# A change to a kernel

A Trainium2 kernel in raw Bass. Each change is traced through the code before it is run; then its result is given, and at the end why.

## The inputs

The reference program's inputs, by name, type and shape:

~~~text
x: float32 [32, 128, 128]
ctx_1024: float32 [32, 128, 128]
mask_1_bf0: bool [1]
mask_BxS2_fk0: float32 [32, 128]
L0_xattn_Wq: float32 [128, 128]
L0_xattn_Wk: float32 [128, 128]
L0_xattn_Wv: float32 [128, 128]
L0_xattn_Wo: float32 [128, 128]
L0_ffn_g1: float32 [128]
L0_ffn_be1: float32 [128]
L0_ffn_mix_w: float32 [128, 128]
L0_ffn_mix_b: float32 [128]
L0_ffn_g2: float32 [128]
L0_ffn_be2: float32 [128]
L0_ffn_router_w: float32 [128, 8]
L0_ffn_w1: float32 [8, 128, 512]
L0_ffn_b1: float32 [8, 512]
L0_ffn_w2: float32 [8, 512, 128]
L0_ffn_b2: float32 [8, 128]
L1_xattn_Wq: float32 [128, 128]
L1_xattn_Wk: float32 [128, 128]
L1_xattn_Wv: float32 [128, 128]
L1_xattn_Wo: float32 [128, 128]
L1_ffn_w1: float32 [512, 128]
L1_ffn_b1: float32 [512]
L1_ffn_w2: float32 [128, 512]
L1_ffn_b2: float32 [128]
L2_xattn_Wq: float32 [128, 128]
L2_xattn_bq: float32 [128]
L2_xattn_Wk: float32 [8, 128]
L2_xattn_bk: float32 [8]
L2_xattn_Wv: float32 [8, 128]
L2_xattn_bv: float32 [8]
L2_xattn_Wo: float32 [128, 128]
L2_xattn_bo: float32 [128]
L2_ffn_m1: float32 [128, 64]
L2_ffn_m2: float32 [64, 8, 64]
L2_ffn_mb: float32 [8, 64]
L2_ffn_w1: float32 [128, 8, 64]
L2_ffn_w2: float32 [64, 8, 128]
L2_ffn_b2: float32 [128]
L3_xattn_w_input: float32 [1, 128]
L3_xattn_dot_scale: float32 [128]
L3_ffn_Wg: float32 [8, 128]
L3_ffn_W1: float32 [8, 128, 512]
L3_ffn_W2: float32 [8, 256, 128]
~~~

## The kernel

This version passes the check below. Parts that the changes do not touch are left out, as marked.

~~~python
import concourse.bass as bass
from concourse import mybir
from contextlib import ExitStack
F32 = mybir.dt.float32
F32R = mybir.dt.float32r
BF16 = mybir.dt.bfloat16
F16 = mybir.dt.float16
FP8 = mybir.dt.float8e4
U32 = mybir.dt.uint32
ALU = mybir.AluOpType
ACT = mybir.ActivationFunctionType
AX = mybir.AxisListType
NB = 32
S = 128
D = 128
TOK = NB * S
GB = 4
GT = GB * S
HALF = GT // 2
NG = NB // GB
# ... lines 21 to 26 left out
LN_EPS = 1e-5
START = 1
CAPACITY = TOK * 2 * 5 // 4 // 8
class Steps:
    def __init__(self, eng, sem):
        self.eng, self.sem, self.base, self.n = eng, sem, 0, 0
    def start(self, base):
        self.base, self.n = base, 0
    def did(self, ins):
        ins.then_inc(self.sem, 1)
        self.n += 1
    def wait(self):
        self.eng.wait_ge(self.sem, self.base + self.n)
    def link(self, ins):
        self.did(ins)
        self.wait()
class Core:
    pass
def end_stage(nc, sems):
    nc.clear_and_free_semaphores(sems)
    nc.all_engine_barrier()
def multi_head_attention(nc, core, name, wq, wk, wv, wo, rope=False, shared_kv=None,
                         load_rest=None, experts=None):
    kd = DH if shared_kv else D
    kheads = 1 if shared_kv else NH
    if rope:
        K1, K2, X, Q1, Q2, V = range(6)
        PLACE = {V: 0, K1: 1, K2: 2, X: 3, Q1: 4, Q2: 5}
# ... lines 55 to 63 stand in the diff
    dve_steps = 2 * (GB * 4 + GB + (2 if rope else 0) + (GB if shared_kv else 0))
    CREDIT = 2
    ctx = ExitStack()
    with ctx:
        def sb(what, shape, dt):
            return ctx.enter_context(nc.sbuf_tensor(f"{name}_{what}", shape, dt))
        def pb(what, dt=F32):
            return ctx.enter_context(nc.psum_tensor(f"{name}_{what}", [128, 2048 // mybir.dt.size(dt)], dt))
        sems = []
        def sem(what):
            sems.append(nc.alloc_semaphore(name=f"{name}_{what}"))
            return sems[-1]
        q_stack = [sb(f"q_stack{i}", [WITH_MAX, NH, HALF], BF16) for i in range(4)]
        k_stack = [sb(f"k_stack{i}", [WITH_MAX, kheads, HALF], BF16) for i in range(4)]
        ctxT = [sb(f"ctxT{i}", [D, GT], F32) for i in range(2)]
        v_pad = [sb(f"v_pad{i}", [S, GB, kheads, VW], F32) for i in range(2)]
        probsT = [sb(f"probsT{i}", [S, NH, S], F32) for i in range(2)]
        k_f = sb("k_f", [kd, GT], F32)
        q_f = sb("q_f", [D, GT], F32)
        raw = [sb(f"raw{i}", [D, 1, 512], F32) for i in range(2)] if experts else None
        rot_f = sb("rot_f", [D, GT], F32) if rope else None
        k_parts = sb("k_parts", [kd, 3, GT], BF16)
        q_parts = sb("q_parts", [D, 3, GT], BF16)
        split_r = sb("split_r", [D, GT], F32)
        stats = sb("stats", [S, GB, 6], F32)
        mv = sb("mv", [S, GB, 2], F32)
        rstd = sb("rstd", [S, GB], F32)
        xn = sb("xn", [S, GB, D], F32)
# ... lines 92 to 111 left out
        mt_copied = sem("mt_copied")
        max_loaded = [sem(f"max_loaded{i}") for i in range(2)]
# ... lines 114 to 123 left out
        x_added = sem("x_added")
# ... lines 125 to 143 left out
        PIECES = 16
        def loop_of(eng):
            return eng.Fori(0, NG // 2)
        block = ctx.enter_context(nc.Block())
        @block.sync
        def _(sp):
            def load_ctx(g, p, at):
                if not (isinstance(g, int) and g < 2):
                    sp.wait_ge(prep_ready, U * (g - 1))
                sp.dma_start(ctxT[p][:, :], core.ctxT_dram[:, bass.ds(at * GT, GT)]).then_inc(ctx_loaded[p], 16)
            def store(g, p, parts, dram, split, written, again):
                sp.wait_ge(split, g + 1)
                for half in range(2):
                    to = dram[p][half].rearrange("i r t -> r i t")
                    now = parts[:, :, half * HALF:(half + 1) * HALF]
                    sp.dma_start(to[:, 0:3, :], now).then_inc(written, 16)
                    if again:
                        sp.dma_start(to[:, 3:5, :], now[:, 0:2, :]).then_inc(written, 16)
            def stack_half(g, p, half):
                slot = 2 * p + half
                if not (isinstance(g, int) and g < 2):
                    sp.wait_ge(pv_done, CREDIT + GB * g - 6 + 2 * half)
                for dest, dram, heads, step, written in ((k_stack[slot], core.k_scratch[kd], kheads, 0, kw_done),
                                                         (q_stack[slot], core.q_scratch, NH, 1, qw_done)):
                    core.settle(sp)
                    sp.wait_ge(written, 32 * (1 + step) * (g + 1))
                    rows = dram[p][half].rearrange("i (d h) t -> (i d) (h t)", h=heads)
                    span = rows.shape[1]
                    three = bass.AP(tensor=rows.tensor, offset=rows.offset,
                                    ap=[[span, 3 * DH], [step * DH * span, 3], [1, span]])
                    if isinstance(g, int) and g == 0 and half == 0 and step == 0:
                        sp.wait_ge(ones_done, 4)
                    sp.dma_start(dest[0:COMBO, :, :].rearrange("r h t -> r (h t)"), three)\
                        .then_inc(stack_loaded[slot], 16)
            def fetch(e, p):
                if experts:
                    if not isinstance(e, int):
                        sp.wait_ge(raw_split, e - 1)
                    sp.dma_start(raw[p][:, :, :], experts[0][:, bass.ds(e, 1), :]).then_inc(raw_loaded[p], 16)
            def prep(g, p, nxt):
# ... lines 184 to 190 stand in the diff
            prep(1, 1, 2)
            if load_rest:
                load_rest(sp)
            fetch(0, 0)
            fetch(1, 1)
            with sp.Fori(0, NG // 2 - 1) as it:
                for gg in range(2):
                    g = it * 2 + gg + 2
                    prep(g, gg, core.wrapped(it * 2 + gg + 3))
                    fetch(g, gg)
            prep(NG, 0, 1)
            sp.wait_ge(ctx_loaded[1], 16 * (NG // 2 + 1))
        def split_rest(eng, own, src, parts, rows, g, use, lead, done):
            eng.wait_ge(lead, g + 1)
            eng.wait_ge(prep_free, U * g + use + 1)
            core.settle(eng)
            own.link(eng.tensor_tensor(split_r[0:rows, :], src[:, :], parts[:, 0, :], ALU.subtract))
            core.settle(eng)
            own.link(eng.tensor_copy(parts[:, 1, :], split_r[0:rows, :]))
            core.settle(eng)
            eng.tensor_tensor(parts[:, 2, :], split_r[0:rows, :], parts[:, 1, :], ALU.subtract).then_inc(done, 1)
            eng.wait_ge(done, g + 1)
            core.settle(eng)
        def values(eng, g, p):
            eng.wait_ge(prep_ready, U * g + V + 1)
            if isinstance(g, int) and g == 0:
                eng.wait_ge(fill_done, 2)
            else:
# ... lines 219 to 221 left out
            dst = v_pad[p][:, :, :, 0:DH]
            if shared_kv:
                ins = eng.tensor_tensor(dst[:, :, 0, :], src[:, :, 0, :],
                                        shared_kv[2][:, None, :].to_broadcast([S, GB, DH]), ALU.add)
            else:
                ins = eng.copy(dst, src)
            ins.then_inc(prep_free, 1)
        def may_overwrite(eng, g, split, written, copies):
            if not (isinstance(g, int) and g == 0):
                eng.wait_ge(split, g)
                eng.wait_ge(written, 32 * copies * g)
                core.settle(eng)
        @block.gpsimd
        def _(pool):
            own = Steps(pool, pool_own)
            for n, t in enumerate(k_stack):
                pool.memset(t[64:WITH_MAX, :, :], 1.0).then_inc(ones_done, 1)
                pool.wait_ge(ones_done, n + 1)
            for t in v_pad:
                own.did(pool.memset(t[:, :, :, :], 0.0))
            own.wait()
            for t in v_pad:
                pool.memset(t[:, :, :, DH:DH + 1], 1.0).then_inc(fill_done, 1)
            def inverse_deviation(g):
                pool.wait_ge(stats_done, g + 1)
                core.settle(pool)
                own.link(pool.tensor_scalar(rstd[:, :], mv[:, :, 1], LN_EPS, None, ALU.add))
                pool.tensor_tensor(rstd[:, :], rstd[:, :], core.minus_half[:, 0:GB], ALU.pow)\
# ... lines 250 to 255 stand in the diff
            split_rest(pool, own, q_f, q_parts, D, 1, QL, q_lead, q_split)
            first = own.n
            steps = 1 + 2 * 2 + (experts is not None)
# ... lines 259 to 267 stand in the diff
                        pool.wait_ge(raw_loaded[gg], 16 * (it + 1))
                        core.settle(pool)
                        own.link(pool.tensor_copy(lead, raw[gg][:, :, :]))
                        core.settle(pool)
                        pool.tensor_tensor(rest, raw[gg][:, :, :], lead.bitcast(F32), ALU.subtract)\
                            .then_inc(raw_split, 1)
                    assert own.n == steps
        @block.scalar
        def _(act):
            scale = float(DH) ** -0.5
            def take_x(g):
                act.wait_ge(prep_ready, U * g + X + 1)
                if not (isinstance(g, int) and g == 0):
                    act.wait_ge(prep_ready, U * (g - 1) + QL + 1)
                act.copy(xnT[:, :], prep_bank[:, :]).then_inc(prep_free, 1)
            def copy_max(b, q):
                act.wait_ge(mt_ready, b + 1)
                act.copy(max_partsT[q % 2][:, :], wo_bank16[0:96, 0:S]).then_inc(mt_copied, 1)
                act.wait_ge(mt_copied, b + 1)
                at = (q % 2) * S
                act.dma_start(q_stack[q // 2 % 4][COMBO:WITH_MAX, :, at:at + S],
                              max_partsT[q % 2][0:3 * NH, :])\
                    .then_inc(max_loaded[q % 2], 16)
            def exps(b, n, c):
                act.wait_ge(st_ready, 4 * b + c + 1)
                if c == 0:
                    act.wait_ge(pv_done, b + CREDIT - 1)
                act.activation(probsT[n % 2][:, c * HQ:(c + 1) * HQ, :], st_bank[c % 2][:, :].rearrange(
# ... lines 296 to 299 left out
                act.copy(out_nT[:, :], t_bank[:, 0:S]).then_inc(ot1_copied, 1)
            def copy_outT(b):
                act.wait_ge(pv_done, b + CREDIT)
                act.wait_ge(t4_ready, START + b)
                act.copy(outT[:, :, :].rearrange("p a q -> p (a q)"), pv_bank[:, :]).then_inc(ot_copied, 1)
            def take_projection(g, use, dst, parts, rows, bias, split, written, copies, lead):
                act.wait_ge(prep_ready, U * g + use + 1)
                core.settle(act)
                may_overwrite(act, g, split, written, copies)
                for to, done in ((dst[:, :], lead), (parts[:, 0, :], prep_free)):
                    if shared_kv:
                        ins = act.activation(to, prep_bank[0:rows, :], ACT.Identity, bias=bias)
                    else:
                        ins = act.copy(to, prep_bank[0:rows, :])
                    ins.then_inc(done, 1)
            def take(use, g, p):
                if use == X:
                    take_x(g)
                elif use == V and not shared_kv:
                    values(act, g, p)
                elif not rope and use == K1:
                    take_projection(g, K1, k_f, k_parts, kd, shared_kv and shared_kv[1], k_split, kw_done, 1, k_lead)
                elif not rope and use == Q1:
                    take_projection(g, Q1, q_f, q_parts, D, shared_kv and shared_kv[0], q_split, qw_done, 2, q_lead)
            act.sem_inc(exp_done, CREDIT)
            act.sem_inc(ot1_copied, START)
            for g in range(2):
# ... lines 327 to 350 stand in the diff
            own.did(dve.memset(max_parts[:, :], 0.0))
            dve.sem_inc(x_added, START)
            dve.memset(pv_bank[:, :], 1.0).then_inc(pv_done, CREDIT)
            own.wait()
            def statistics(at):
                for j in range(GB):
                    own.did(dve.bn_stats(stats[:, j, :], core.x_tile(at * GB + j)))
                own.wait()
                core.settle(dve)
                for j in range(GB):
                    last = dve.bn_aggr(mv[:, j, :], stats[:, j, :])
                last.then_inc(stats_done, 1)
            def normalise(g, at):
                dve.wait_ge(rstd_done, g + 1)
                dve.wait_ge(stats_done, g + 1)
                if not (isinstance(g, int) and g == 0):
                    dve.wait_ge(prep_ready, U * (g - 1) + X + 1)
                for j in range(GB):
                    last = dve.tensor_scalar(xn[:, j, :], core.x_tile(at * GB + j), mv[:, j, 0:1],
                                             rstd[:, j:j + 1], ALU.subtract, ALU.mult)
                last.then_inc(xn_done, 1)
            def rotate(g, use, dst, parts, split, written, copies, lead):
                first = use in (K1, Q1)
                table, into = (core.rope_cos, dst) if first else (core.rope_sin, rot_f)
                dve.wait_ge(prep_ready, U * g + use + 1)
                if first:
                    may_overwrite(dve, g, split, written, copies)
# ... lines 378 to 385 left out
            def prep(use, g, p):
                if use == V and shared_kv:
                    values(dve, g, p)
                elif rope and use in (K1, K2):
                    rotate(g, use, k_f, k_parts, k_split, kw_done, 1, k_lead)
                elif rope and use in (Q1, Q2):
                    rotate(g, use, q_f, q_parts, q_split, qw_done, 2, q_lead)
            def row_max(b, c):
                dve.wait_ge(s_ready, 4 * b + c + 1)
                dve.tensor_reduce(neg_max[:, c * HQ:(c + 1) * HQ], s_bank[c % 2][:, :].rearrange(
                    "q (a k) -> q a k", a=HQ), AX.X, ALU.max, negate=True).then_inc(max_done, 1)
            def split_max(b):
                dve.wait_ge(max_done, 4 * (b + 1))
                if not (isinstance(b, int) and b == 0):
                    dve.wait_ge(mt_ready, b)
                own.link(dve.tensor_copy(max_parts[:, 0:NH], neg_max[:, :]))
                own.link(dve.tensor_tensor(max_r[:, :], neg_max[:, :], max_parts[:, 0:NH], ALU.subtract))
                own.link(dve.tensor_copy(max_parts[:, NH:2 * NH], max_r[:, :]))
                dve.tensor_tensor(max_parts[:, 2 * NH:3 * NH], max_r[:, :], max_parts[:, NH:2 * NH],
                                  ALU.subtract).then_inc(m_split, 1)
                dve.wait_ge(m_split, b + 1)
            def divide(b):
                dve.wait_ge(t4_ready, START + b + 1)
                dve.wait_ge(t1_ready, START + b)
                out = t_bank[:, :].rearrange("q (c a v) -> q c a v", a=HQ, c=4)
                sums = rsum[:, :].rearrange("q (c a) -> q c a", c=4)
                own.link(dve.reciprocal(sums, out[:, :, :, DH]))
                dve.tensor_tensor(out_n[:, :].rearrange("q (c a d) -> q c a d", c=4, a=HQ), out[:, :, :, 0:DH],
                                  sums[:, :, :, None].to_broadcast([S, 4, HQ, DH]), ALU.mult).then_inc(o_norm, 1)
            def add_bias(b):
                if shared_kv:
                    own.did(dve.tensor_tensor(core.x_tile(b - 1), core.x_tile(b - 1), shared_kv[3], ALU.add))
            def add_x(b):
                if shared_kv:
                    own.wait()
                dve.wait_ge(wo_ready, START + b + 1)
                dve.tensor_tensor(core.x_tile(b - 1), core.x_tile(b - 1), wo_bank[:, 0:D], ALU.add)\
                    .then_inc(x_added, 1)
            for g in range(2):
                statistics(g)
                normalise(g, g)
                for use in range(U - g):
                    prep(use, g, g)
                    if use == KL and g == 0:
# ... lines 430 to 436 stand in the diff
            head = own.n
            with loop_of(dve) as it:
# ... lines 439 to 463 stand in the diff
            add_bias(NB)
            add_x(NB)
        @block.tensor
        def _(pe):
            def scores(b, n, c):
                slot, at = n // 2 % 4, (n % 2) * S
                if c == 0 and n % 2 == 0:
                    rounds = 1 + n // (2 * GB) + (0 if isinstance(b, int) else scores.it)
                    pe.wait_ge(stack_loaded[slot], STACKED * rounds)
                if not (isinstance(b, int) and b == 0 and c < 2):
                    pe.wait_ge(max_done, 4 * b + c - 1)
                for a in range(HQ):
                    h = c * HQ + a
                    last = pe.matmul(s_bank[c % 2][:, a * S:(a + 1) * S], q_stack[slot][0:COMBO, h, at:at + S],
                                     k_stack[slot][0:COMBO, h % kheads, at:at + S], start=True, stop=True)
                last.then_inc(s_ready, 1)
            def scoresT(b, n, c):
                pe.wait_ge(exp_done, 4 * b + c - 1 + CREDIT)
                if c == 0:
                    pe.wait_ge(max_loaded[n % 2], PIECES * (4 * scores.it + n // 2 + 1))
                slot, at = n // 2 % 4, (n % 2) * S
                for a in range(HQ):
                    h = c * HQ + a
                    last = pe.matmul(st_bank[c % 2][:, a * S:(a + 1) * S], k_stack[slot][:, h % kheads, at:at + S],
                                     q_stack[slot][:, h, at:at + S], start=True, stop=True)
                last.then_inc(st_ready, 1)
            def probs_v(b, n, c):
                pe.wait_ge(exp_done, 4 * b + c + 1 + CREDIT)
                if c == 0:
                    pe.wait_ge(ot_copied, b + 1)
                p = n // GB % 2
                for a in range(HQ):
                    h = c * HQ + a
                    last = pe.matmul(pv_bank[a * VW:(a + 1) * VW, c * S:(c + 1) * S],
                                     v_pad[p][:, n % GB, h % kheads, :], probsT[n % 2][:, h, :], start=True, stop=True)
                if c == 3:
# ... lines 500 to 507 stand in the diff
                pe.wait_ge(ot1_copied, START + b)
                for a in range(HQ):
                    last = pe.transpose(t_bank[:, a * S:(a + 1) * S], outT[:, a, :], core.ident[:, :])
                last.then_inc(t4_ready, 1)
            def transpose_out(b):
                pe.wait_ge(o_norm, b + 1)
                pe.transpose(t_bank[:, 0:S], out_n[:, :], core.ident[:, :]).then_inc(t1_ready, 1)
            def project_out(b):
                pe.wait_ge(ot1_copied, START + b + 1)
# ... lines 517 to 523 stand in the diff
                    pe.wait_ge(prep_free, U * g + use)
                if use == K1:
                    pe.wait_ge(ctx_loaded[p], 16 * rounds)
                if use in (K1, K2) and use is not None:
                    w = wk[0] if use == K1 else wk[1]
                    ins = pe.matmul(prep_bank[0:kd, :], w, ctxT[p][:, :], start=True, stop=True)
                elif use == X:
                    pe.wait_ge(xn_done, g + 1)
                    for j in range(GB):
                        ins = pe.transpose(prep_bank[:, j * S:(j + 1) * S], xn[:, j, :], core.ident[:, :])
                elif use == V:
                    for j in range(GB):
                        ins = pe.matmul(prep_bank[:, j * D:(j + 1) * D], ctxT[p][:, j * S:(j + 1) * S], wv,
                                        start=True, stop=True)
                else:
                    w = wq[0] if use == Q1 else wq[1]
                    ins = pe.matmul(prep_bank[:, :], w, xnT[:, :], start=True, stop=True)
                ins.then_inc(prep_ready, 1)
            for started in (t4_ready, t1_ready, wo_ready):
                pe.sem_inc(started, START)
            for g in range(2):
                for use in range(U - g):
                    prep(g, g, 1, use)
            for c in range(4):
                scores(0, 0, c)
# ... lines 549 to 580 stand in the diff
    end_stage(nc, sems)
class Norm:
    def __init__(self, core, sb, sem, own, per_group=1):
        self.core, self.own, self.per = core, own, per_group
        self.stats = sb("stats", [S, GB, 6], F32)
        self.mv = sb("mv", [S, GB, 2], F32)
        self.rstd = sb("rstd", [S, GB], F32)
        self.stats_done = sem("stats_done")
        self.rstd_done = sem("rstd_done")
    def statistics(self, dve, tiles):
        for j in range(GB):
            self.own.did(dve.bn_stats(self.stats[:, j, :], tiles[j]))
        self.own.wait()
        self.core.settle(dve)
        for j in range(GB):
            last = dve.bn_aggr(self.mv[:, j, :], self.stats[:, j, :])
        last.then_inc(self.stats_done, 1)
    def inverse_root(self, pool, own, k):
        pool.wait_ge(self.stats_done, k + 1)
        self.core.settle(pool)
        own.link(pool.tensor_scalar(self.rstd[:, :], self.mv[:, :, 1], LN_EPS, None, ALU.add))
        pool.tensor_tensor(self.rstd[:, :], self.rstd[:, :], self.core.minus_half[:, 0:GB], ALU.pow)\
            .then_inc(self.rstd_done, 1)
    def apply(self, dve, k, tiles, outs):
        dve.wait_ge(self.rstd_done, k + 1)
        dve.wait_ge(self.stats_done, k + 1)
        for j in range(GB):
            last = dve.tensor_scalar(outs[j], tiles[j], self.mv[:, j, 0:1], self.rstd[:, j:j + 1],
# ... lines 609 to 620 left out
def first(g):
    return isinstance(g, int) and g == 0
def quantised_ffn(nc, core, name, w1T, b1, wq, bq):
    FC = 4
    ctx = ExitStack()
    with ctx:
# ... lines 627 to 639 left out
        x_added = sem("x_added")
# ... lines 641 to 646 left out
        def _(pool):
# ... lines 648 to 650 left out
            with pool.Fori(0, NG) as g:
# ... lines 652 to 654 left out
        def _(dve):
            own_d.eng = dve
            dve.sem_inc(x_added, START)
            def front(g, at):
                tiles = [core.x_tile(at * GB + j) for j in range(GB)]
                norm.statistics(dve, tiles)
# ... lines 661 to 665 left out
            with dve.Fori(0, NG) as g:
# ... lines 667 to 672 left out
                dve.tensor_tensor(x4, x4, y16[:, :, :].rearrange("t b d -> t (b d)"), ALU.add)\
                    .then_inc(x_added, 1)
                assert own_d.n == PER
        @block.scalar
        def _(act):
            def copy_xT(g, p):
                act.wait_ge(t_ready, g + 1)
                if not (isinstance(g, int) and g < 2):
# ... lines 681 to 683 left out
            with act.Fori(0, NG // 2) as it:
# ... lines 685 to 697 left out
        def _(pe):
# ... lines 699 to 709 left out
            with pe.Fori(0, NG // 2) as it:
                for p in range(2):
# ... lines 712 to 720 left out
                    pe.wait_ge(x_added, START + g)
# ... lines 722 to 728 left out
def chosen_unit_ffn(nc, core, name, m1, m2b, w1, w2, b2, to_clear):
# ... lines 730 to 734 left out
    with ctx:
# ... lines 736 to 766 left out
        x_added = sem("x_added")
# ... lines 768 to 782 left out
        def _(pool):
# ... lines 784 to 791 left out
            with pool.Fori(0, NG) as g:
# ... lines 793 to 798 left out
        def _(dve):
# ... lines 800 to 802 left out
            def statistics(at):
                norm.statistics(dve, [core.x_tile(at * GB + j) for j in range(GB)])
            def normalise(g, at):
                if not first(g):
                    dve.wait_ge(t_ready, g)
                norm.apply(dve, g, [core.x_tile(at * GB + j) for j in range(GB)],
                           [xn[:, j, :] for j in range(GB)]).then_inc(xn_done, 1)
            def mark(b, q):
# ... lines 811 to 813 left out
                dve.tensor_reduce(top[q][:, :], blocks(l_bank[q]), AX.X, ALU.max).then_inc(top_red, 1)
# ... lines 815 to 823 left out
            def add_x(b):
                dve.wait_ge(y_ready, CREDIT + b)
                dve.tensor_tensor(core.x_tile(b - 1), core.x_tile(b - 1), y_bank[:, 0:D], ALU.add).then_inc(x_added, 1)
            for g in range(2):
                statistics(g)
                normalise(g, g)
            mark(0, 0)
            head = own_d.n
            with dve.Fori(0, NG) as g:
                own_d.start(head + GB * g)
                for n in range(GB):
# ... lines 835 to 840 left out
                    if n == 2:
                        statistics(core.wrapped(g + 2))
                    if n == 3:
                        normalise(g + 2, core.wrapped(g + 2))
            add_x(NB)
        @block.scalar
        def _(act):
            def copy_xT(g, p):
                act.wait_ge(t_ready, g + 1)
                if not (isinstance(g, int) and g < 2):
                    act.wait_ge(m_ready, GB * (g - 1))
                act.copy(xnT[p][:, :], t_bank[:, :]).then_inc(t_copied, 1)
            def copy_lr(g, p):
                act.wait_ge(lr_ready, g + 1)
                if not (isinstance(g, int) and g < 2):
# ... lines 856 to 871 left out
            with act.Fori(0, NG // 2) as it:
# ... lines 873 to 881 left out
        def _(pe):
# ... lines 883 to 892 left out
            def logits(b, n, g):
# ... lines 894 to 896 left out
                if not (isinstance(b, int) and b < 2):
# ... lines 898 to 920 left out
            def result(b, q):
                pe.wait_ge(h_done, START + b + 1)
                pe.wait_ge(x_added, b + 1)
# ... lines 924 to 937 left out
            with pe.Fori(0, NG // 2) as it:
# ... lines 939 to 950 left out
def one_head_attention(nc, core, name, w_in, dot_scale):
    ctx = ExitStack()
    with ctx:
# ... lines 954 to 960 left out
        loaded = [sem(f"loaded{i}") for i in range(2)]
# ... lines 962 to 980 left out
        x_added = sem("x_added")
# ... lines 982 to 986 left out
        def _(sp):
            def load(p, at):
                sp.dma_start(ctxT[p][:, :], core.ctxT_dram[:, bass.ds(at * GT, GT)]).then_inc(loaded[p], 16)
                sp.dma_start(mask[p][:, :], core.mask_dram[bass.ds(at, 1), :].to_broadcast([S, GT])).then_inc(loaded[p], 16)
# ... lines 991 to 996 left out
            with sp.Fori(0, NG // 2 - 1) as it:
# ... lines 998 to 1002 left out
            sp.wait_ge(att_done, NG - 1)
            load(0, 0)
        @block.gpsimd
        def _(pool):
# ... lines 1007 to 1009 left out
            with pool.Fori(0, NG) as g:
# ... lines 1011 to 1013 left out
        def _(dve):
            own_d.eng = dve
            dve.sem_inc(x_added, START)
            def statistics(at):
                norm.statistics(dve, [core.x_tile(at * GB + j) for j in range(GB)])
            def normalise(g, at):
                if not first(g):
                    dve.wait_ge(t_ready, g)
                norm.apply(dve, g, [core.x_tile(at * GB + j) for j in range(GB)],
                           [xn[:, j, :] for j in range(GB)]).then_inc(xn_done, 1)
            def masked(g, p, rounds):
                dve.wait_ge(loaded[p], 32 * rounds)
                dve.wait_ge(a_ready, g + 1)
                if not (isinstance(g, int) and g < 2):
# ... lines 1028 to 1031 left out
                dve.tensor_reduce(neg_max[p][:, :], att[p][:, :, :], AX.X, ALU.max, negate=True).then_inc(max_done, 1)
            for g in range(2):
                statistics(g)
                normalise(g, g)
            masked(0, 0, 1)
            statistics(2)
            normalise(2, 2)
            head = own_d.n
            with dve.Fori(0, NG // 2) as it:
                for p in range(2):
# ... lines 1042 to 1044 left out
                    statistics(core.wrapped(g + 3))
                    dve.wait_ge(exp_done, GB * (g + 2))
                    own_d.link(dve.reciprocal(rsum[:, :], sums[p][:, :]))
                    normalise(g + 3, core.wrapped(g + 3))
# ... lines 1049 to 1052 left out
                    last.then_inc(x_added, 1)
        @block.scalar
        def _(act):
# ... lines 1056 to 1062 left out
            def exps(g, p):
                act.wait_ge(max_done, g + 1)
                if not (isinstance(g, int) and g < 2):
                    act.wait_ge(p_ready, START + g - 1)
                    act.wait_ge(x_added, START + g - 1)
# ... lines 1068 to 1075 left out
            with act.Fori(0, NG // 2) as it:
# ... lines 1077 to 1084 left out
        def _(pe):
# ... lines 1086 to 1092 left out
            def logits(g, p, rounds):
                pe.wait_ge(loaded[p], 32 * rounds)
# ... lines 1095 to 1103 left out
            def output(g, p, it):
# ... lines 1105 to 1112 left out
                pe.wait_ge(x_added, START + g)
# ... lines 1114 to 1122 left out
            with pe.Fori(0, NG // 2) as it:
# ... lines 1124 to 1128 left out
def expert_ffn(nc, core, name, w1_lead, w1_rest, w2_dram, b1, router_w, dense=None, capacity=None):
# ... lines 1130 to 1134 left out
    with ctx:
# ... lines 1136 to 1157 left out
        if capacity:
            chosen16 = sb("chosen16", [S, GB, NE], BF16)
            place = sb("place", [S, GB, NE])
            counts = sb("counts", [S, GB, NE])
            before = sb("before", [S, GB + 1, NE])
# ... lines 1163 to 1207 left out
        def _(pool):
# ... lines 1209 to 1217 left out
            with pool.Fori(0, NG // 2) as it:
                for gg in range(2):
                    g = it * 2 + gg
# ... lines 1221 to 1223 left out
                    split_r(g + 1, 1 - gg)
        @block.vector
        def _(dve):
# ... lines 1227 to 1230 left out
            def step_n(g, at, p):
                tiles = [core.x_tile(at * GB + j) for j in range(GB)]
                norm.statistics(dve, tiles)
                own.did(norm.apply(dve, g * LN, tiles, rows(xh)))
                own.wait()
                norm.statistics(dve, rows(xh))
# ... lines 1237 to 1241 left out
            def step_mix(g, at, p):
# ... lines 1243 to 1250 left out
                norm.statistics(dve, rows(x1))
            def step_r(g, at, p):
# ... lines 1253 to 1256 left out
                else:
                    tiles = [core.x_tile(at * GB + j) for j in range(GB)]
                    norm.statistics(dve, tiles)
# ... lines 1260 to 1278 left out
            def step_logits(g, at, p):
                dve.wait_ge(l_ready, g + 1)
                logits = r_bank[:, 0:GB * NE].rearrange("t (b e) -> t b e", b=GB)
                if dense:
                    own.link(dve.tensor_reduce(lmax[:, :], logits, AX.X, ALU.max))
# ... lines 1284 to 1288 left out
            def step_gates(g, at, p):
                dve.wait_ge(e_done, g + 1)
                if dense:
                    own.link(dve.tensor_reduce(psum_[:, :], pr[:, :, :], AX.X, ALU.add))
# ... lines 1293 to 1296 left out
                    if not (isinstance(g, int) and g < 2):
# ... lines 1298 to 1311 left out
            def step_capacity(g, at, p):
# ... lines 1313 to 1321 left out
                own.link(dve.tensor_tensor(place[:, :, :], both[:, 0, :, :], before[:, 0:GB, :], ALU.add))
                if not (isinstance(g, int) and g < 2):
                    dve.wait_ge(y_added, CREDIT + NE * (g - 1))
                dve.scalar_tensor_tensor(gates[p][:, :, :], place[:, :, :], float(capacity), pr[:, :, :],
# ... lines 1326 to 1346 left out
            def gate_values(i, e):
                if not (isinstance(i, int) and i < 2):
# ... lines 1349 to 1361 left out
            with dve.Fori(0, NG // 2) as it:
                own.start(head + it * core.moe_steps(dense) * 2)
                for gg in range(2):
                    g = it * 2 + gg
                    for e in range(NE):
                        if capacity:
                            gate_values(g * NE + e + 1, gg * NE + e + 1)
                        if dense and e == 0:
                            step_b2(g, g, gg)
                        for s in D_STEPS.get(e, []):
                            steps[s](g + 1, g + 1, 1 - gg)
                        add_expert(g, e, gg)
                assert own.n == core.moe_steps(dense) * 2, (own.n, head)
        @block.scalar
        def _(act):
# ... lines 1377 to 1379 left out
            def step_r(g, p):
                act.wait_ge(r_ready, g + 1)
                if not (isinstance(g, int) and g < 2):
# ... lines 1383 to 1396 left out
            def activate(i, e):
                for f in range(FC):
                    act.wait_ge(h_ready, START + HC * i + f + 1)
                    if dense:
                        if f == 0 and not (isinstance(i, int) and i < 2):
# ... lines 1402 to 1413 left out
            with act.Fori(0, NG // 2) as it:
                for gg in range(2):
                    g = it * 2 + gg
                    for e in range(NE):
                        activate(g * NE + e + 1, gg * NE + e + 1)
                        for s in A_STEPS.get(e, []):
                            steps[s](g + 1, 1 - gg)
        @block.tensor
        def _(pe):
# ... lines 1423 to 1501 left out
            with pe.Fori(0, NG // 2) as it:
                for gg in range(2):
                    g = it * 2 + gg
                    for e in range(NE):
                        hidden.group = g + (e + 1) // NE
                        hidden(g * NE + e + 1, gg * NE + e + 1, (gg + (e + 1) // NE) % 2)
                        if dense and e == 0:
                            step_b2(g, gg)
                        result(g, e)
                        for s in T_STEPS.get(e, []):
                            steps[s](g + 1, 1 - gg)
    end_stage(nc, sem.all)
def capacity_ffn(nc, core, name, w1_lead, w1_rest, w2_dram, router_w, capacity, slots_in, slots_out, out):
    NE, FC = 8, w2_dram.shape[2]
    RT = 8
    NR = NB // RT
# ... lines 1518 to 1525 left out
    with ctx:
        sb, pb, sem = names(nc, ctx, name)
        w2 = sb("w2", [128, NE, FC, D])
        stats = sb("stats", [S, NB, 6])
        mv = sb("mv", [S, NB, 2])
        rstd = sb("rstd", [S, NB])
        xn = sb("xn", [S, NB, D])
# ... lines 1533 to 1540 left out
        place = sb("place", [S, RT, NE])
# ... lines 1542 to 1546 left out
        index = sb("index", [S, 2, 2, NB], U32)
        diff = [sb(f"diff{i}", [S, RT]) for i in range(2)]
        share = sb("share", [S, 2, RT])
        gates = sb("gates", [S, 2, NB])
# ... lines 1551 to 1587 left out
        x_added = sem("x_added")
# ... lines 1589 to 1594 left out
        def _(sp):
# ... lines 1596 to 1603 left out
            sp.wait_ge(scattered, 16 * 2 * NB)
# ... lines 1605 to 1610 left out
            for g in range(NG):
                sp.wait_ge(x_added, GB * (g + 1))
                sp.dma_start(out_rows[:, g * GB:(g + 1) * GB, :],
                             core.x_group(g).rearrange("t (b d) -> t b d", b=GB)).then_inc(out_stored, 16)
            sp.wait_ge(out_stored, 16 * NG)
        @block.gpsimd
        def _(pool):
# ... lines 1618 to 1635 left out
            for b in range(NB):
                if b >= RING:
                    pool.wait_ge(x_added, b - RING + 1)
# ... lines 1639 to 1644 left out
        def _(dve):
# ... lines 1646 to 1648 left out
            def statistics(c):
                for b in range(c * RT, (c + 1) * RT):
                    own.did(dve.bn_stats(stats[:, b, :], core.x_tile(b)))
                own.wait()
                core.settle(dve)
                for b in range(c * RT, (c + 1) * RT):
                    last = dve.bn_aggr(mv[:, b, :], stats[:, b, :])
                last.then_inc(stats_done, 1)
            def normalise(c):
                dve.wait_ge(rstd_done, c + 1)
                for b in range(c * RT, (c + 1) * RT):
                    last = dve.tensor_scalar(xn[:, b, :], core.x_tile(b), mv[:, b, 0:1], rstd[:, b:b + 1],
                                             ALU.subtract, ALU.mult)
                    if b % GB == GB - 1:
                        last.then_inc(xn_done, 1)
            def choose(c):
# ... lines 1665 to 1667 left out
                for k, left in enumerate((logits, rest_l[:, :, :])):
                    own.link(dve.tensor_reduce(top[:, k, :], left, AX.X, ALU.max))
# ... lines 1670 to 1672 left out
                    own.link(dve.tensor_reduce(best[:, k, :], mark[:, :, :], AX.X, ALU.min))
# ... lines 1674 to 1681 left out
            def locate(c):
# ... lines 1683 to 1685 left out
                own.did(dve.tensor_tensor(place[:, :, :], earlier[:, 0:RT, :],
# ... lines 1687 to 1690 left out
                own.link(dve.tensor_tensor(placed[:, :, :, :], pick[c % 2][:, :, :, :],
                                           place[:, None, :, :].to_broadcast([S, 2, RT, NE]), ALU.mult))
                own.link(dve.tensor_reduce(slot[:, :, :], placed[:, :, :, :], AX.X, ALU.add))
# ... lines 1694 to 1710 left out
            statistics(0)
            statistics(1)
            normalise(0)
            normalise(1)
            choose(0)
            statistics(2)
            statistics(3)
            locate(0)
            normalise(2)
            choose(1)
            locate(1)
            normalise(3)
# ... lines 1723 to 1744 left out
            for b in range(NB):
                dve.wait_ge(gathered[b % RING], 32 * (b // RING + 1))
                for k in range(2):
# ... lines 1748 to 1751 left out
                    else:
                        ins.then_inc(x_added, 1)
        @block.scalar
        def _(act):
# ... lines 1756 to 1767 left out
            for c in range(NR):
                exponent(c)
                if 2 * c + 5 < NG:
# ... lines 1771 to 1799 left out
        def _(pe):
# ... lines 1801 to 1807 left out
            def logits(g):
                c, half = g // 2, g % 2
# ... lines 1810 to 1812 left out
                for j in range(GB):
                    at = (half * GB + j) * NE
# ... lines 1815 to 1835 left out
            def turn_slots(u):
# ... lines 1837 to 1839 left out
                else:
                    pe.wait_ge(t_copied, NG)
# ... lines 1842 to 1879 left out
def program(nc, ap, out, stages=range(8)):
    core = Core()
    ctx = ExitStack()
    with ctx:
# ... lines 1884 to 1887 left out
        x_sb = sb("x_sb", [S, (1 + NB + GB) * D])
        x_all = x_sb[:, D:(1 + NB) * D].rearrange("t (b d) -> t b d", d=D)
        core.x_tile = lambda b: x_sb[:, bass.ds((b + 1) * D, D)]
        core.wrapped = lambda g: g % NG
        core.x_group = lambda g: x_sb[:, bass.ds(g * GT + D, GT)]
        core.moe_steps = lambda dense: 37 if dense else 31
        settled = ctx.enter_context(nc.semaphore("settled"))
        core.settle = lambda eng: eng.sem_inc(settled, 1)
        core.ctxT_dram, core.ctx_dram, core.mask_dram = ap["ctxT"], ap["ctx"], ap["mask"]
        core.q_scratch = [dram(f"q_scratch{i}", (2, 5, D, HALF), BF16) for i in range(2)]
        core.k_scratch = {n: [dram(f"k_scratch{n}_{i}", (2, 3, n, HALF), BF16) for i in range(2)] for n in (D, DH)}
        slots_in, slots_out = (dram(what, (8 * CAPACITY, D), F32) for what in ("slots_in", "slots_out"))
        core.ident = sb("ident", [128, 128])
        core.ident16 = sb("ident16", [128, 128], BF16)
        core.rope_cos = sb("rope_cos", [D, S])
        core.rope_sin = sb("rope_sin", [D, S])
        core.minus_half = sb("minus_half", [128, 2 * GB])
        core.ones_row = sb("ones_row", [1, S])
        core.iota8 = sb("iota8", [S, 8])
        core.earlier = sb("earlier", [S, S], BF16)
        wide_earlier = sb("wide_earlier", [S, S])
        core.ones16 = sb("ones16", [S, S], BF16)
        core.first_tie = sb("first_tie", [128, 128], BF16)
# ... lines 1911 to 1957 left out
        with nc.Block() as block:
# ... lines 1959 to 1967 left out
            def _(pool):
                pool.memset(x_sb[:, 0:D], 0.0)
                pool.memset(x_sb[:, (1 + NB) * D:], 0.0)
# ... lines 1971 to 2011 left out
def shape_constants():
# ... lines 2013 to 2018 left out
    half = 4
# ... lines 2020 to 2023 left out
    c["rope_cos"] = np.ascontiguousarray(cos[:, d % half].T).astype(np.float32)
    c["rope_sin"] = np.ascontiguousarray((sin[:, d % half] * np.where(d < half, -1.0, 1.0)).T).astype(np.float32)
# ... lines 2026 to 2084 left out
~~~

## The check

Each version is built for the chip and then run in the instruction-level simulator with its race detector on. The run must end, and the outputs must be finite and agree with the reference within bounds. A version can fail by a data race, a semaphore race, a deadlock, NaN or inf, wrong values, a read of memory that it has not written, or a refusal by the build. The simulator fills memory that was never written with NaN and refuses most reads of bytes that still belong to an earlier tile.

## Change 1, to the kernel above

~~~diff
--- before.py
+++ after.py
@@ -55,9 +55,10 @@
     else:
         K1, X, Q1, V = range(4)
         K2 = Q2 = None
-        PLACE = {V: 0, K1: 1, X: 3, Q1: 4}
+        PLACE = {V: 0, K1: 1, X: 2, Q1: 3}
     U = V + 1
-    STATISTICS, NORMALISE = 0, 2
+    PLACES = 3
+    STATISTICS, NORMALISE = 9, 11
     def uses_at(place, g):
         return [(use, g + (1 if use == V else 2)) for use, at in PLACE.items() if at == place]
     QL, KL = (Q2, K2) if rope else (Q1, K1)
@@ -184,7 +185,7 @@
                 load_ctx(g + 1, 1 - p, nxt)
                 store(g, p, k_parts, core.k_scratch[kd], k_split, kw_done, False)
                 store(g, p, q_parts, core.q_scratch, q_split, qw_done, True)
-                for half in range(1 if isinstance(g, int) and g == NG else 2):
+                for half in range(2):
                     stack_half(g, p, half)
             load_ctx(0, 0, 0)
             prep(0, 0, 1)
@@ -250,6 +251,7 @@
                     .then_inc(rstd_done, 1)
             inverse_deviation(0)
             inverse_deviation(1)
+            inverse_deviation(2)
             pool.wait_ge(q_split, 1)
             core.settle(pool)
             split_rest(pool, own, k_f, k_parts, kd, 1, KL, k_lead, k_split)
@@ -259,9 +261,9 @@
             with loop_of(pool) as it:
                 for gg in range(2):
                     own.start(first + (it * 2 + gg) * steps)
-                    inverse_deviation(it * 2 + gg + 2)
                     split_rest(pool, own, k_f, k_parts, kd, it * 2 + gg + 2, KL, k_lead, k_split)
                     split_rest(pool, own, q_f, q_parts, D, it * 2 + gg + 2, QL, q_lead, q_split)
+                    inverse_deviation(it * 2 + gg + 3)
                     if experts:
                         e = it * 2 + gg
                         lead, rest = (t[:, bass.ds(e, 1), :] for t in experts[1:])
@@ -327,24 +329,27 @@
                 for use in range(U - g):
                     take(use, g, g)
             copy_max(0, 0)
+            copy_max(1, 1)
             with loop_of(act) as it:
                 for n in range(2 * GB):
                     b = it * (2 * GB) + n
                     def place(j):
-                        for use, g in uses_at(2 * (n % GB) + j, it * 2 + n // GB):
+                        for use, g in uses_at(PLACES * (n % GB) + j, it * 2 + n // GB):
                             take(use, g, (n // GB + (1 if use == V else 2)) % 2)
                     copy_outT(b)
                     exps(b, n, 0)
-                    copy_max(b + 1, n + 1)
                     exps(b, n, 1)
+                    copy_max(b + 2, n + 2)
                     place(0)
                     exps(b, n, 2)
                     copy_out(b)
                     exps(b, n, 3)
                     place(1)
+                    place(2)
             copy_outT(NB)
             copy_out(NB)
-            act.wait_ge(max_loaded[0], PIECES * (NB // 2 + 1))
+            for loaded in max_loaded:
+                act.wait_ge(loaded, PIECES * (NB // 2 + 1))
         @block.vector
         def _(dve):
             own = Steps(dve, dve_own)
@@ -430,7 +435,9 @@
                         split_rest(dve, own, k_f, k_parts, kd, g, KL, k_lead, k_split)
                     if use == QL and g == 0:
                         split_rest(dve, own, q_f, q_parts, D, g, QL, q_lead, q_split)
-            for b in range(2):
+            statistics(2)
+            normalise(2, 2)
+            for b in range(3):
                 for c in range(4):
                     row_max(b, c)
                 split_max(b)
@@ -439,25 +446,26 @@
                 own.start(head + it * dve_steps)
                 for n in range(2 * GB):
                     b = it * (2 * GB) + n
-                    ahead = it * 2 + n // GB + 2
+                    ahead = it * 2 + n // GB + 3
                     def place(j):
-                        at = 2 * (n % GB) + j
+                        at = PLACES * (n % GB) + j
                         if at == STATISTICS:
                             statistics(core.wrapped(ahead))
                         if at == NORMALISE:
                             normalise(ahead, core.wrapped(ahead))
                         for use, g in uses_at(at, it * 2 + n // GB):
                             prep(use, g, (n // GB + (1 if use == V else 2)) % 2)
-                    row_max(b + 2, 0)
-                    row_max(b + 2, 1)
+                    row_max(b + 3, 0)
+                    row_max(b + 3, 1)
                     divide(b)
                     add_bias(b)
                     place(0)
-                    row_max(b + 2, 2)
-                    row_max(b + 2, 3)
+                    row_max(b + 3, 2)
+                    row_max(b + 3, 3)
                     add_x(b)
-                    split_max(b + 2)
+                    split_max(b + 3)
                     place(1)
+                    place(2)
             assert own.n == dve_steps, own.n
             own.start(head + dve_steps * (NG // 2))
             divide(NB)
@@ -500,8 +508,10 @@
                     last.then_inc(pv_done, 1)
             def transpose_max(b):
                 pe.wait_ge(m_split, b + 1)
-                if not (isinstance(b, int) and b == 0):
-                    pe.wait_ge(x_added, START + b - 1)
+                if not isinstance(b, int):
+                    pe.wait_ge(x_added, START + b - 2)
+                elif b == 1:
+                    pe.wait_ge(mt_copied, 1)
                 pe.transpose(wo_bank16[0:96, 0:S], max_parts[:, :], core.ident16[:, :]).then_inc(mt_ready, 1)
             def transpose_outT(b):
                 pe.wait_ge(ot_copied, b + 1)
@@ -517,7 +527,7 @@
                 if isinstance(b, int) and b == NB:
                     pe.wait_ge(x_added, START + b)
                 else:
-                    pe.wait_ge(mt_copied, b + 2)
+                    pe.wait_ge(mt_copied, b + 3)
                 pe.matmul(wo_bank[:, 0:D], out_nT[:, :], wo, start=True, stop=True).then_inc(wo_ready, 1)
             def prep(g, p, rounds, use):
                 if not (isinstance(g, int) and U * g + use == 0):
@@ -549,32 +559,36 @@
             for c in range(4):
                 scores(1, 1, c)
             transpose_max(0)
+            for c in range(4):
+                scores(2, 2, c)
+            transpose_max(1)
             with loop_of(pe) as it:
                 for n in range(2 * GB):
                     b = it * (2 * GB) + n
                     scores.it = it
                     def place(j):
-                        for use, g in uses_at(2 * (n % GB) + j, it * 2 + n // GB):
+                        for use, g in uses_at(PLACES * (n % GB) + j, it * 2 + n // GB):
                             ahead = n // GB + (1 if use == V else 2)
                             prep(g, ahead % 2, it + 1 + ahead // 2, use)
                     scoresT(b, n, 0)
-                    scores(b + 2, n + 2, 0)
-                    transpose_max(b + 1)
+                    scores(b + 3, n + 3, 0)
+                    transpose_max(b + 2)
                     scoresT(b, n, 1)
                     transpose_outT(b)
-                    scores(b + 2, n + 2, 1)
+                    scores(b + 3, n + 3, 1)
                     place(0)
                     scoresT(b, n, 2)
-                    scores(b + 2, n + 2, 2)
+                    scores(b + 3, n + 3, 2)
                     probs_v(b, n, 0)
                     probs_v(b, n, 1)
                     transpose_out(b)
                     scoresT(b, n, 3)
-                    scores(b + 2, n + 2, 3)
+                    scores(b + 3, n + 3, 3)
                     place(1)
                     project_out(b)
                     probs_v(b, n, 2)
                     probs_v(b, n, 3)
+                    place(2)
             transpose_outT(NB)
             transpose_out(NB)
             project_out(NB)
~~~

### Trace

1. The hunks, in order.
 - `PLACE` without rope moves X to 2 and Q1 to 3. `PLACES = 3`, statistics at place 9, normalise at place 11.
 - sync: `prep(NG)` now calls `stack_half` for both halves (`stack_loaded[1]`).
 - gpsimd: `inverse_deviation(2)` is added up front. In the loop it becomes g+3, after both splits (`rstd`, `stats_done`).
 - scalar: `copy_max(1, 1)` is added before the loop, and b+2 is copied in the loop after exps c=1 (`max_partsT`, `max_loaded`, `wo_bank16`). Both `max_loaded` are awaited at the end.
 - vector: statistics and normalise of group 2 and maxima of three batches come up front, then b+3 in the loop.
 - tensor: scores run three ahead and `transpose_max` two ahead. The wait of `transpose_max` becomes `x_added >= START + b - 2`, with `mt_copied >= 1` for b == 1. `project_out` waits `mt_copied >= b + 3`. Scores of batch 2 and `transpose_max(1)` join the prologue, and a third place is added.

2. Stack slots. Does a deeper lookahead read a slot too early? A slot holds two batches, so four slots hold eight. `stack_half(g)` waits `pv_done >= CREDIT + 4g - 6 + 2*half`, so batches through 4g-7+2*half are finished, which are exactly the old occupants. Scores at n+3 = 10 use slot 1 with rounds 2+it. In the last trip (it=3) that is 5 rounds, and groups 0, 2, 4, 6, 8 give five loads because half 1 of NG is now loaded. In the next trip n+3 = 3 uses slot 1, already awaited at n+3 = 10 (trip 0: by prologue `scores(2, 2, 0)`). The reads are covered.

3. Group statistics. Counts: groups 0, 1, 2 up front plus ahead = 3..10 give 11. The last Pool call is `inverse_deviation(10)`, which needs `stats_done >= 11`. `normalise(g+3)` at place 11 waits `prep_ready >= U*(g+2)+X+1`, issued by PE at place 3 or 2 of group g, so `xn` is free. `rstd` is rewritten only after `stats_done`, which vector raises after the previous normalise in its FIFO queue. In the prologue, `normalise(2)` needs X of group 1, which `range(U - g)` includes.

4. Can Pool block the others? `inverse_deviation(2)` waits `stats_done >= 3`. Vector reaches `statistics(2)` after its group 0 and 1 preps, and those printed need only `k_split >= 1` and `q_split >= 1`, raised by vector's own `split_rest`. In the loop, Pool makes both splits of g+2 before waiting on statistics of g+3, and raw pieces follow. SP's fetch of e waits `raw_split >= e - 1`, that is Pool iteration e-2, whose statistics vector reaches in group e-2. No cycle appears.

5. The third place. PE's K2 prep waits for K1's `prep_free`, which vector gives in `place(1)` after `add_x(b)` and `split_max(b+3)`. PE has already issued `project_out(b)`, all scores of b+3 and `transpose_max(b+2)`. ACT's `place(0)` needs V, prepared by PE after `scoresT(b, n, 1)`. These meet in order.

6. `max_partsT[q % 2]`. `copy_max(b + 2)` rewrites the buffer that the DMA of batch b reads. ACT has passed `exps(b, n, 0)`, which needs `st_ready >= 4b+1`. PE's `scoresT(b, n, 0)` had waited `max_loaded[n % 2]` for batch b. The DMA is complete, and the next increment on that semaphore cannot precede the wait. Final counts are 17 on each parity (0..32 even, 1..33 odd), matching `NB // 2 + 1`.

7. `max_parts`. `split_max(b+3)` waits `mt_ready >= b+3`, meaning `transpose_max(b+2)` has read it. In the prologue, `split_max(2)` waits `mt_ready >= 2`, met by `transpose_max(1)`. The operand is protected.

8. `wo_bank16`, middle trip. Does `transpose_max(b+2)` overwrite before `copy_max(b+1)` has read? It waits `x_added >= START + b`, so `add_x(b-1)` is done, hence `project_out(b-1)`, which waited `mt_copied >= b+2`, that is `copy_max(b+1)`. For b=1: `x_added >= START+1` gives `project_out(0)`, which waited `mt_copied >= 3`. The chain holds from b=1.

9. `wo_bank16`, first trips. `transpose_max(0)` has no predecessor. `transpose_max(1)` waits `mt_copied >= 1`, after `copy_max(0)`. In the loop at b=0, `transpose_max(2)` has a loop expression as argument, so it takes `not isinstance(b, int)` and waits `x_added >= START + 0`. That is met at once by `dve.sem_inc(x_added, START)`; no `project_out` precedes it. Its other wait is `m_split >= 3`.

10. Does something else put `copy_max(1, 1)` before that write? PE between `transpose_max(1)` and `transpose_max(2)` issues `scoresT(0, 0, 0)` and `scores(3, 3, 0)`.
 - The first waits `exp_done >= CREDIT - 1` (= 1), given by `act.sem_inc(exp_done, CREDIT)` at the start, and `max_loaded[0] >= 16`, which is the DMA of `copy_max(0)`, issued before `copy_max(1)`.
 - The second skips `stack_loaded` (n=3 is odd) and waits `max_done >= 11`, from vector's batch 2.
 - `m_split >= 3` comes from `split_max(2)`, which needs `mt_ready >= 2` from PE itself, not the ACT copy.
 - `mt_copied >= 2` is waited by nobody on this path; `project_out(0)` asks for 3, but later.
 - `exps(0, 0, 0)` would follow the copy on ACT, yet its effect is first needed at later `scoresT`/`probs_v`.

 The old version was closed here: the loop's first was `transpose_max(1)`, after `max_loaded[0]` had shown `copy_max(0)` finished.

11. So PE's transpose into `wo_bank16[0:96, 0:S]` for batch 2 and ACT's read of those same bytes for batch 1 have no order between them. The Trainium skill's PSUM page states that TensorE writing and ScalarE reading one bank and quadrant at the same time is a collision that the hardware does not arbitrate. Even if ACT usually finishes first, no semaphore carries that.

12. Weighing. Slots, statistics, places and the DMA buffer close. The open place is the first loop transpose of the maxima, present in every attention stage. A race detector going by waits should meet it in the first trip; wrong values would be a secondary effect, and no deadlock was found. The forecast is a data race on the bank of `wo_bank16`.

Verdict before the run: it fails with a data race (chance of passing: 5 in 100).

### Result

The version failed with a data race.

~~~text
PsumBankConflict: PSUM bank conflict (core 0): PE WRITE(A0_wo_bank) and the earlier Activation READ(A0_wo_bank) both use PSUM bank 6, partitions 0-31, and nothing orders them: the earlier instruction is Activation instruction #14 and engine PE is only synchronized with Activation instructions through #12.
Prior Instruction I-547 : ACT TensorCopy wait:S[A0_mt_ready]>=2 out=[dt.bfloat16@A0_max_partsT1_set:[[128, 96], [1, 128]]] in=[dt.bfloat16@A0_wo_bank_set:[[1024, 96], [1, 128]]]  update:S[A0_mt_copied]++1
Current Instruction I-1736 :  PE Matmult wait:S[A0_x_added]>=R[PE_tmp_1733] out=[dt.bfloat16@A0_wo_bank_set:[[1024, 96], [1, 128]]] in=[dt.bfloat16@ident16_set:[[128, 128], [1, 128]], dt.bfloat16@A0_max_parts_set:[[96, 128], [1, 96]]] start_tensor_calc=True stop_tensor_calc=True is_transpose=True tile_size=(128, 128) tile_position=(0, 0)  update:S[A0_mt_ready]++1
~~~

## Trying a fix

Steps 9 and 10 found this. The earlier read, I-547, waits `A0_mt_ready` >= 2, so it is `copy_max(1, 1)`, ACT #14. The write, I-1736, waits only `A0_x_added`: it is the first `transpose_max(b + 2)`, with PE synchronized through ACT #12. It needs `mt_copied >= 2`.

~~~diff
--- before.py
+++ after.py
@@ -511,6 +511,6 @@
                 if not isinstance(b, int):
                     pe.wait_ge(x_added, START + b - 2)
-                elif b == 1:
-                    pe.wait_ge(mt_copied, 1)
+                if not (isinstance(b, int) and b == 0):
+                    pe.wait_ge(mt_copied, b)
                 pe.transpose(wo_bank16[0:96, 0:S], max_parts[:, :], core.ident16[:, :]).then_inc(mt_ready, 1)
             def transpose_outT(b):
~~~

Every `transpose_max(b)` after the first now waits for the copy of batch b - 1, and the loop still waits `x_added`, which protects the read of `add_x`. The next increment of `mt_copied` needs `mt_ready` from this transpose, so it follows the wait. `copy_max(1, 1)` precedes the ACT loop and needs only `transpose_max(1)`, so no cycle is seen. A second fault hidden in a left-out line or a later attention stage is the remaining risk. Chance of passing: 88 in 100.

The patched version passed the check.

The pass confirms that ordering ACT's copy of batch 1 before PE's next transpose removes the race, though the patched version was not run on a chip. The patch cures the fault, and the lookahead stays. It gives up only PE's freedom to run ahead of that copy.

"waits only `A0_x_added`" is too narrow: `pe.wait_ge(m_split, b + 1)` comes first. "needs only `transpose_max(1)`" omits ACT's earlier `take` calls and `copy_max(0, 0)`.

## Why change 1 failed

The deciding rule is in the Trainium skill's PSUM page: TensorE writing while ScalarE reads one bank and quadrant collides, with an error and wrong data. Before the change, the load of batch 0's maxima ordered the loop's first transpose after their copy. The maxima could also be overwritten before they are copied. A chip is exposed, though whether the two overlap there is not run.

The trace in hindsight. Steps 9 and 10 decided it, and they hold.

Step 4 is false in "those printed need only `k_split >= 1` and `q_split >= 1`". With rope, group 1's `may_overwrite` on the vector engine also waits `kw_done >= 32` and `qw_done >= 64`, and `rotate` waits `prep_ready`. Its conclusion does not change.

Step 12 is too wide in "present in every attention stage": the printed transpose belongs to `multi_head_attention`, and the printed lines of `one_head_attention` take maxima into `neg_max` but show no transpose of them through a shared bank.

The other counts recompute: 11 statistics, 17 loads per parity, 5 rounds, `max_done >= 11`, `exp_done >= 1`.

The patched version, which changes just the waits on `mt_copied` in `transpose_max`, supports the conclusions of steps 2 to 7 in the simulator. Step 4 leans partly on vector lines that are left out.

To carry over. When a software pipeline is deepened by one batch, check the first loop trip separately: a wait such as `x_added >= START + b - 2` that protects a shared PSUM bank can be met by its initial credit, while no wait on the tensor engine covers the extra prologue copy.
